# First version of a two-layer pre-activation group-norm and depthwise-conv kernel: banded fp16 matmuls, five hand-synchronised engine streams, dynamic loops over 32 channel groups

A Trainium2 kernel in raw Bass, reviewed for correctness before it was run.

## The reference

~~~python
import numpy as np
import jax
import jax.numpy as jnp
def _softmax(x, axis=-1):
    return jax.nn.softmax(x, axis=axis)
def _gelu(x):
    return jax.nn.gelu(x, approximate=True)
def _silu(x):
    return jax.nn.silu(x)
def _sigmoid(x):
    return jax.nn.sigmoid(x)
def _layernorm(x, axis=-1, eps=1e-05):
    m = jnp.mean(x, axis=axis, keepdims=True)
    v = jnp.var(x, axis=axis, keepdims=True)
    return (x - m) / jnp.sqrt(v + eps)
def _scatter_add(tgt, idx, src, axis=0):
    return tgt.at[idx].add(src)
def _segment_sum(src, seg, n):
    return jax.ops.segment_sum(src, seg, n)
kernel_name = 'mk_conv_preact_d2_conv_nchw192_r2_73b36b'
def setup_inputs(seed: int=0):
    np.random.seed(seed)
    _w = jnp.asarray
    def _rec_inputs():
        import jax
        import jax.numpy as jnp
        _gk = jax.random.key(seed)
        x = -0.0001836 + 1 * jax.random.normal(jax.random.fold_in(_gk, 1), (4, 96, 128, 128), jnp.float32)
        return x
    x = _rec_inputs()
    def _L0_conv_setup():
        import jax, jax.numpy as jnp
        import numpy as np
        B, C, H, W = (8, 96, 128, 128)
        def _dwconv(x, w, pad):
            return jax.lax.conv_general_dilated(x, w, window_strides=(1, 1), padding=[(pad, pad), (pad, pad)], dimension_numbers=('NCHW', 'OIHW', 'NCHW'), feature_group_count=x.shape[1])
        key = jax.random.key(seed)
        k1, k2, k3, k4, k5 = jax.random.split(key, 5)
        x = jax.random.normal(k1, (B, C, H, W), dtype=jnp.float32)
        w1 = jax.random.normal(k2, (C, 1, 1, 1), dtype=jnp.float32) * 0.1
        w3 = jax.random.normal(k3, (C, 1, 3, 3), dtype=jnp.float32) * 0.1
        w5 = jax.random.normal(k4, (C, 1, 5, 5), dtype=jnp.float32) * 0.1
        alpha = jax.random.normal(k5, (4,), dtype=jnp.float32)
        return {'x': x, 'w1': w1, 'w3': w3, 'w5': w5, 'alpha': alpha}
    _L0_conv_all = _L0_conv_setup()
    _L0_conv_in = {k: v for k, v in _L0_conv_all.items() if k in ('w1', 'w3', 'w5', 'alpha')}
    del _L0_conv_all
    def _L1_conv_setup():
        import jax, jax.numpy as jnp
        import numpy as np
        from jax import lax
        key = jax.random.key(seed)
        k1, k2, k3 = jax.random.split(key, 3)
        B, C, H, W = (16, 96, 64, 64)
        x = jax.random.normal(k1, (B, C, H, W), dtype=jnp.float32)
        fan_in = 9.0
        bound = 1.0 / np.sqrt(fan_in)
        w = jax.random.uniform(k2, (1, 1, 3, 3), jnp.float32, -bound, bound)
        b = jax.random.uniform(k3, (1,), jnp.float32, -bound, bound)
        return {'x': x, 'w': w, 'b': b}
    _L1_conv_all = _L1_conv_setup()
    _L1_conv_in = {k: v for k, v in _L1_conv_all.items() if k in ('w', 'b')}
    del _L1_conv_all
    return {'x': x, 'L0_conv_w1': _L0_conv_in['w1'], 'L0_conv_w3': _L0_conv_in['w3'], 'L0_conv_w5': _L0_conv_in['w5'], 'L0_conv_alpha': _L0_conv_in['alpha'], 'L1_conv_w': _L1_conv_in['w'], 'L1_conv_b': _L1_conv_in['b']}
def reference(x, L0_conv_w1, L0_conv_w3, L0_conv_w5, L0_conv_alpha, L1_conv_w, L1_conv_b):
    import jax
    import jax.numpy as jnp
    def _L0_conv_ref(x, w1, w3, w5, alpha):
        import jax, jax.numpy as jnp
        import numpy as np
        B, C, H, W = (8, 96, 128, 128)
        def _dwconv(x, w, pad):
            return jax.lax.conv_general_dilated(x, w, window_strides=(1, 1), padding=[(pad, pad), (pad, pad)], dimension_numbers=('NCHW', 'OIHW', 'NCHW'), feature_group_count=x.shape[1])
        out1 = _dwconv(x, w1, 0)
        out3 = _dwconv(x, w3, 1)
        out5 = _dwconv(x, w5, 2)
        return alpha[0] * x + alpha[1] * out1 + alpha[2] * out3 + alpha[3] * out5
    def _L1_conv_ref(x, w, b):
        import jax, jax.numpy as jnp
        import numpy as np
        from jax import lax
        B, C, H, W = x.shape
        xr = x.reshape(B * C, 1, H, W)
        y = lax.conv_general_dilated(xr, w, window_strides=(1, 1), padding=((1, 1), (1, 1)), dimension_numbers=('NCHW', 'OIHW', 'NCHW'))
        y = y + b[None, :, None, None]
        return y.reshape(B, C, H, W)
    def _gn(v, G=32, eps=1e-05):
        B_, C_, H_, W_ = v.shape
        g = v.reshape(B_, G, C_ // G, H_, W_)
        m = jnp.mean(g, axis=(2, 3, 4), keepdims=True)
        s = jnp.var(g, axis=(2, 3, 4), keepdims=True)
        return ((g - m) / jnp.sqrt(s + eps)).reshape(v.shape)
    def _ln_c(v, eps=1e-06):
        m = jnp.mean(v, axis=1, keepdims=True)
        s = jnp.var(v, axis=1, keepdims=True)
        return (v - m) / jnp.sqrt(s + eps)
    def _ln_t(v, eps=1e-05):
        m = jnp.mean(v, axis=-1, keepdims=True)
        s = jnp.var(v, axis=-1, keepdims=True)
        return (v - m) / jnp.sqrt(s + eps)
    def _to_tokens(v):
        B_, C_, H_, W_ = v.shape
        return v.reshape(B_, C_, H_ * W_).transpose(0, 2, 1)
    def _from_tokens(t, like):
        B_, C_, H_, W_ = like.shape
        return t.transpose(0, 2, 1).reshape(B_, C_, H_, W_)
    x = x + _L0_conv_ref(_gn(x), L0_conv_w1, L0_conv_w3, L0_conv_w5, L0_conv_alpha)
    x = x + _L1_conv_ref(_gn(x), L1_conv_w, L1_conv_b)
    return x
_drawn_inputs = setup_inputs
def setup_inputs(seed=0):
    import zlib
    import numpy as np
    out = dict(_drawn_inputs(seed))
    spreads = {}
    factors = {}
    for name, (base, spread) in spreads.items():
        noise = np.random.default_rng([zlib.crc32(name.encode()), seed]).standard_normal(out[name].shape)
        drawn = base * np.exp(spread * noise) if base else spread * noise
        out[name] = jnp.asarray(drawn.astype(out[name].dtype))
    for name, factor in factors.items():
        out[name] = (out[name] * factor).astype(out[name].dtype)
    return out
~~~

## The kernel

A first version; none has passed the check yet.

The kernel streams one group of three channels at a time, with image rows on partitions. Each depthwise convolution is a set of matmuls against banded Toeplitz matrices, built from a small DRAM scratch and reversed on GpSimd. Weights and normalised activations are split into fp16 high and low parts, scaled by powers of two, so that three fp16 products per tap give nearly fp32 accuracy. Layer 1 of group k, layer 2 of group k-1 and the statistics of group k+1 overlap on all five engines, with two parities of several buffers and counting semaphores between them.

~~~python
import concourse.bass as bass
from concourse import mybir
from contextlib import ExitStack
def preact_conv_stack(nc: bass.Bass, x: bass.AP, w1: bass.AP, w3: bass.AP, w5: bass.AP, alpha: bass.AP,
                      w_b: bass.AP, b_b: bass.AP, out: bass.AP):
    fp32 = mybir.dt.float32
    fp16 = mybir.dt.float16
    i32 = mybir.dt.int32
    ALU = mybir.AluOpType
    ACT = mybir.ActivationFunctionType
    AX = mybir.AxisListType
    NB, C, H, W = x.shape
    GROUPS = 32
    CG = C // GROUPS
    NU = GROUPS
    CH = NB * W
    K5 = 5
    PAD = K5 // 2
    WP = W + 2 * PAD
    NM = 2 * K5
    TOEP = 2 * H - 1
    NK = C + 1
    GN_EPS = 1e-5
    HALF = CG * W // 2
    G_SCALE = 256.0
    W_SCALE = 2.0 ** 14
    ctx = ExitStack()
    with ctx:
        def sb(name, shape, dt=fp32):
            return ctx.enter_context(nc.sbuf_tensor(name, shape, dt))
        def sem(name):
            return ctx.enter_context(nc.semaphore(name))
        diag_dram = nc.dram_tensor("diag_scratch", [NK, TOEP * NM], fp16, kind="Internal").ap()
        unscale_dram = nc.dram_tensor("unscale_scratch", [NK, 1], fp32, kind="Internal").ap()
        k_w1 = sb("k_w1", [NK, 1])
        k_w3 = sb("k_w3", [NK, 3, 3])
        k_w5 = sb("k_w5", [NK, K5, K5])
        k_alpha = sb("k_alpha", [NK, 4])
        kern = sb("kern", [NK, K5, K5])
        k_mid = sb("k_mid", [NK, 1])
        k_max = sb("k_max", [NK, 1])
        k_min = sb("k_min", [NK, 1])
        k_pow = sb("k_pow", [NK, 1])
        k_inv = sb("k_inv", [NK, 1])
        k_unscale = sb("k_unscale", [NK, 1])
        diag = sb("diag", [NK, TOEP, NM], fp16)
        unscale = sb("unscale", [H, NK])
        bias_b = sb("bias_b", [H, 1])
        ones_mean = sb("ones_mean", [H, H])
        ones_var = sb("ones_var", [H, H])
        eps_t = sb("eps_t", [H, 1])
        band3 = sb("band3", [H, H * NM], fp16)
        xt = sb("xt", [H, 2, NB, CG, W])
        band3_raw = sb("band3_raw", [H, H * NM], fp16)
        band_raw = sb("band_raw", [H, 2, CG, H * NM], fp16)
        band5 = sb("band5", [H, 2, CG, H * NM], fp16)
        x1 = sb("x1", [H, 2, NB, CG, W])
        gn_f = [sb(f"gn_f{s}", [H, NB, CG, W]) for s in "XY"]
        gn_hi = [sb(f"gn_hi{s}", [H, 2, NB, CG, WP], fp16) for s in "XY"]
        gn_lo = [sb(f"gn_lo{s}", [H, 2, NB, CG, WP], fp16) for s in "XY"]
        conv_b = sb("conv_b", [H, 2, CG, CH])
        out_t = sb("out_t", [H, 2, CG, CH])
        stats = [sb(f"stats{s}", [H, NB, 6]) for s in "XY"]
        mean = [sb(f"mean{s}", [H, NB]) for s in "XY"]
        dev = [sb(f"dev{s}", [H, NB, 2]) for s in "XY"]
        var = [sb(f"var{s}", [H, NB]) for s in "XY"]
        std = [sb(f"std{s}", [H, NB]) for s in "XY"]
        r0 = [sb(f"r0{s}", [H, NB]) for s in "XY"]
        nt = [sb(f"nt{s}", [H, 3, NB]) for s in "XY"]
        g_mul = [sb(f"g_mul{s}", [H, NB]) for s in "XY"]
        g_add = [sb(f"g_add{s}", [H, NB]) for s in "XY"]
        ps1 = ctx.enter_context(nc.psum_tensor("ps1", [H, CG, CH], fp32))
        ps2 = ctx.enter_context(nc.psum_tensor("ps2", [H, CG, CH], fp32))
        ps_s = [ctx.enter_context(nc.psum_tensor(f"ps_s{s}", [H, 512], fp32)) for s in "XY"]
        k_in = sem("k_in")
        k_zero = sem("k_zero")
        diag_zero = sem("diag_zero")
        k_step = sem("k_step")
        k_out = sem("k_out")
        c_in = sem("c_in")
        const_ready = sem("const_ready")
        pads_zero = sem("pads_zero")
        flipped = sem("flipped")
        flip3_done = sem("flip3_done")
        x_in = [sem(f"x_in{p}") for p in range(2)]
        band_in = [sem(f"band_in{p}") for p in range(2)]
        stored = [sem(f"stored{p}") for p in range(2)]
        conv_done = [sem("conv1_done"), sem("conv2_done")]
        evac1_done = sem("evac1_done")
        stats_done = [sem(f"stats_done{s}") for s in "XY"]
        mean_done = [sem(f"mean_done{s}") for s in "XY"]
        dev_done = [sem(f"dev_done{s}") for s in "XY"]
        var_done = [sem(f"var_done{s}") for s in "XY"]
        var_read = [sem(f"var_read{s}") for s in "XY"]
        std_done = [sem(f"std_done{s}") for s in "XY"]
        norm_step = [sem(f"norm_step{s}") for s in "XY"]
        g_mul_done = [sem(f"g_mul_done{s}") for s in "XY"]
        affine_ready = [sem(f"affine_ready{s}") for s in "XY"]
        gn_done = [sem(f"gn_done{s}") for s in "XY"]
        hi_done = [sem(f"hi_done{s}") for s in "XY"]
        lo_done = [sem(f"lo_done{s}") for s in "XY"]
        conv_b_done = sem("conv_b_done")
        out_done = sem("out_done")
        X, Y = 0, 1
        STEPS = 7
        block = ctx.enter_context(nc.Block())
        def over_slots(eng, slot):
            slot(0, 0)
            slot(1, 1)
            slot(2, 0)
            with eng.Fori(3, NU - 1, 2) as k:
                slot(k, 1)
                slot(k + 1, 0)
            slot(NU - 1, 1)
            slot(NU, 0)
        def first(k):
            return isinstance(k, int) and k == 0
        def last(k):
            return isinstance(k, int) and k == NU
        def early(k):
            return isinstance(k, int) and k < 2
        @block.sync
        def _(sp):
            sp.wait_ge(k_zero, 5)
            with nc.allow_non_contiguous_dma(reason="a few small weights"):
                sp.dma_start(k_w1[0:C, :], w1.rearrange("c a h w -> c (a h w)")).then_inc(k_in, 16)
                sp.dma_start(k_w3[0:C, :, :], w3.rearrange("c a h w -> c (a h) w")).then_inc(k_in, 16)
                sp.dma_start(k_w5[0:C, :, :], w5.rearrange("c a h w -> c (a h) w")).then_inc(k_in, 16)
                sp.dma_start(k_alpha[0:C, :], alpha.rearrange("(a n) -> a n", a=1).to_broadcast([C, 4])).then_inc(k_in, 16)
                sp.dma_start(k_w3[C:NK, :, :], w_b.rearrange("c a h w -> c (a h) w")).then_inc(k_in, 16)
                sp.dma_start(bias_b[:, :], b_b.rearrange("(a n) -> a n", a=1).to_broadcast([H, 1])).then_inc(c_in, 16)
            def load_x(k, p, c):
                sp.dma_start(xt[:, p, :, c, :], x[:, bass.ds(CG * k + c, 1), :, :].rearrange("b c h w -> h (b c) w"))\
                  .then_inc(x_in[p], 16)
            def load_band(k, p, c):
                row = diag_dram[bass.ds(CG * k + c, 1), :]
                sp.dma_start(band_raw[:, p, c, :], bass.AP(row.tensor, row.offset, [[NM, H], [1, H * NM]]))\
                  .then_inc(band_in[p], 16)
            for k in range(2):
                for c in range(CG):
                    load_x(k, k, c)
            sp.wait_ge(k_step, 12)
            sp.dma_start(diag_dram[:, :], diag[:, :, :].rearrange("k d m -> k (d m)")).then_inc(k_out, 16)
            sp.dma_start(unscale_dram[:, :], k_unscale[:, :]).then_inc(k_out, 16)
            sp.wait_ge(k_out, 32)
            for c in range(CG):
                load_band(0, 0, c)
            with nc.allow_non_contiguous_dma(reason="one value for each partition and kernel"):
                sp.dma_start(unscale[:, :], unscale_dram.rearrange("k a -> a k").to_broadcast([H, NK])).then_inc(c_in, 16)
            shared = diag_dram[C:NK, :]
            sp.dma_start(band3_raw[:, :], bass.AP(shared.tensor, shared.offset, [[NM, H], [1, H * NM]])).then_inc(c_in, 16)
            for c in range(CG):
                load_band(1, 1, c)
            def slot(k, p, loads=True):
                if not first(k):
                    for c in range(CG):
                        sp.wait_ge(out_done, CG * (k - 1) + c + 1)
                        sp.dma_start(out[:, bass.ds(CG * (k - 1) + c, 1), :, :].rearrange("b c h w -> h (b c) w"),
                                     out_t[:, 1 - p, c, :].rearrange("h (b w) -> h b w", b=NB))\
                          .then_inc(stored[1 - p], 16)
            def fetch(k, p):
                for c in range(CG):
                    sp.wait_ge(evac1_done, CG * k + c + 1)
                    load_x(k + 2, p, c)
                for c in range(CG):
                    sp.wait_ge(flipped, CG * k + c + 1)
                    load_band(k + 2, p, c)
            fetch(0, 0)
            with sp.Fori(1, NU - 3, 2) as k:
                fetch(k, 1)
                slot(k, 1)
                fetch(k + 1, 0)
                slot(k + 1, 0)
            fetch(NU - 3, 1)
            slot(NU - 3, 1)
            slot(NU - 2, 0)
            slot(NU - 1, 1)
            slot(NU, 0)
            for p in range(2):
                sp.wait_ge(stored[p], 16 * CG * NU // 2)
        @block.tensor
        def _(pe):
            def conv(which, k, p, c, taps):
                src_hi, src_lo, dst = gn_hi[which], gn_lo[which], (ps1, ps2)[which]
                band = band5[:, p, c, :] if which == X else band3[:, :]
                parts = [(t, m, src) for t in taps for m, src in ((t, src_hi), (t, src_lo), (K5 + t, src_hi))]
                for n, (t, m, src) in enumerate(parts):
                    mm = nc.tensor.matmul(dst[:, c, :], band[:, m::NM], src[:, p, :, c, t:t + W],
                                          start=(n == 0), stop=(n == len(parts) - 1))
                mm.then_inc(conv_done[which], 1)
            def mean_product(s, n):
                pe.wait_ge(stats_done[s], n + 1)
                nc.tensor.matmul(ps_s[s][:, 0:2 * NB], ones_mean[:, :],
                                 stats[s][:, :, :].rearrange("h b (e s) -> h b e s", e=2)[:, :, :, 1],
                                 start=True, stop=True).then_inc(mean_done[s], 1)
            def var_product(s, n):
                pe.wait_ge(dev_done[s], n + 1)
                nc.tensor.matmul(ps_s[s][:, 0:6 * NB], ones_var[:, :], stats[s][:, :, :].rearrange("h b s -> h (b s)"),
                                 start=True, stop=True).then_inc(var_done[s], 1)
            pe.wait_ge(const_ready, 3)
            pe.wait_ge(pads_zero, 8)
            mean_product(X, 0)
            var_product(X, 0)
            pe.wait_ge(flip3_done, 1)
            def slot(k, p):
                if not last(k):
                    pe.wait_ge(hi_done[X], NB * (k + 1))
                    pe.wait_ge(lo_done[X], k + 1)
                    for c in range(CG):
                        pe.wait_ge(flipped, CG * k + c + 1)
                        if not first(k):
                            pe.wait_ge(evac1_done, CG * (k - 1) + c + 1)
                        conv(X, k, p, c, range(K5))
                        if not (isinstance(k, int) and k == NU - 1):
                            if c == 0:
                                pe.wait_ge(var_read[X], k + 1)
                                mean_product(X, k + 1)
                            elif c == 1:
                                var_product(X, k + 1)
                for c in range(CG):
                    if not first(k):
                        if c == 0:
                            pe.wait_ge(hi_done[Y], NB * k)
                            pe.wait_ge(lo_done[Y], k)
                        if not early(k):
                            pe.wait_ge(conv_b_done, CG * (k - 2) + c + 1)
                        conv(Y, k - 1, 1 - p, c, range(1, K5 - 1))
                    if not last(k):
                        if c == 1:
                            if not first(k):
                                pe.wait_ge(var_read[Y], k)
                            mean_product(Y, k)
                        elif c == 2:
                            var_product(Y, k)
            over_slots(pe, slot)
        @block.scalar
        def _(act):
            act.wait_ge(const_ready, 3)
            def root(s, n):
                act.wait_ge(norm_step[s], STEPS * n + 3)
                nc.scalar.activation(std[s][:, :], var[s][:, :], ACT.Sqrt, bias=eps_t[:, 0:1]).then_inc(std_done[s], 1)
            def normalize(s, n, p, src):
                act.wait_ge(affine_ready[s], n + 1)
                if not first(n):
                    act.wait_ge(lo_done[s], n)
                if not early(n):
                    act.wait_ge(conv_done[s], CG * (n - 1))
                for b in range(NB):
                    nc.scalar.activation(gn_f[s][:, b, :, :], src[:, p, b, :, :], ACT.Identity,
                                         bias=g_add[s][:, b:b + 1], scale=g_mul[s][:, b:b + 1]).then_inc(gn_done[s], 1)
                    nc.scalar.activation(gn_hi[s][:, p, b, :, PAD:PAD + W], src[:, p, b, :, :], ACT.Identity,
                                         bias=g_add[s][:, b:b + 1], scale=g_mul[s][:, b:b + 1]).then_inc(hi_done[s], 1)
            root(X, 0)
            normalize(X, 0, 0, xt)
            act.wait_ge(c_in, 48)
            def slot(k, p):
                if not first(k):
                    root(Y, k - 1)
                    normalize(Y, k - 1, 1 - p, x1)
                if not last(k) and not (isinstance(k, int) and k == NU - 1):
                    root(X, k + 1)
                    normalize(X, k + 1, 1 - p, xt)
                if not first(k):
                    for c in range(CG):
                        act.wait_ge(conv_done[Y], CG * (k - 1) + c + 1)
                        if not early(k) and not (isinstance(k, int) and k < 3):
                            act.wait_ge(out_done, CG * (k - 3) + c + 1)
                        nc.scalar.activation(conv_b[:, 1 - p, c, :], ps2[:, c, :], ACT.Identity, bias=bias_b[:, 0:1],
                                             scale=unscale[:, C:NK]).then_inc(conv_b_done, 1)
            over_slots(act, slot)
        @block.vector
        def _(dve):
            for t in (k_w1[:, :], k_w3[:, :, :], k_w5[:, :, :], k_alpha[:, :]):
                nc.vector.memset(t, 0.0).then_inc(k_zero, 1)
            dve.wait_ge(k_zero, 4)
            nc.vector.memset(k_alpha[C:NK, 2:3], 1.0).then_inc(k_zero, 1)
            nc.vector.memset(ones_mean[:, :], 1.0 / (2 * H)).then_inc(const_ready, 1)
            nc.vector.memset(ones_var[:, :], 1.0 / (2 * H * HALF)).then_inc(const_ready, 1)
            nc.vector.memset(eps_t[:, :], GN_EPS).then_inc(const_ready, 1)
            for s in (X, Y):
                for part in (gn_hi, gn_lo):
                    for at in (0, PAD + W):
                        nc.vector.memset(part[s][:, :, :, :, at:at + PAD].rearrange("h p b c w -> h (p b c) w"), 0.0)\
                          .then_inc(pads_zero, 1)
            dve.wait_ge(k_in, 80)
            nc.vector.tensor_scalar(kern[:, :, :], k_w5[:, :, :], k_alpha[:, 3:4], None, ALU.mult).then_inc(k_step, 1)
            nc.vector.scalar_tensor_tensor(out=k_mid[:, :], in0=k_w1[:, :], scalar=k_alpha[:, 1:2], in1=k_alpha[:, 0:1],
                                           op0=ALU.mult, op1=ALU.add).then_inc(k_step, 1)
            dve.wait_ge(k_step, 2)
            nc.vector.scalar_tensor_tensor(out=kern[:, 1:4, 1:4], in0=k_w3[:, :, :], scalar=k_alpha[:, 2:3],
                                           in1=kern[:, 1:4, 1:4], op0=ALU.mult, op1=ALU.add).then_inc(k_step, 1)
            dve.wait_ge(k_step, 3)
            nc.vector.tensor_tensor(kern[:, 2, 2:3], kern[:, 2, 2:3], k_mid[:, :], ALU.add).then_inc(k_step, 1)
            dve.wait_ge(k_step, 4)
            nc.vector.tensor_reduce(k_max[:, :], kern[:, :, :], AX.XY, ALU.max)
            nc.vector.tensor_reduce(k_min[:, :], kern[:, :, :], AX.XY, ALU.min).then_inc(k_step, 1)
            dve.wait_ge(k_step, 5)
            nc.vector.scalar_tensor_tensor(out=k_pow[:, :], in0=k_min[:, :], scalar=-1.0, in1=k_max[:, :],
                                           op0=ALU.mult, op1=ALU.max).then_inc(k_step, 1)
            dve.wait_ge(k_step, 6)
            nc.vector.tensor_scalar(k_pow[:, :], k_pow[:, :], 2.0 ** -100, None, ALU.max).then_inc(k_step, 1)
            dve.wait_ge(k_step, 7)
            nc.vector.tensor_scalar(k_pow[:, :].bitcast(i32), k_pow[:, :].bitcast(i32), 0x7F800000, None,
                                    ALU.bitwise_and).then_inc(k_step, 1)
            dve.wait_ge(k_step, 8)
            nc.vector.reciprocal(k_inv[:, :], k_pow[:, :])
            nc.vector.tensor_scalar(k_unscale[:, :], k_pow[:, :], 1.0 / (W_SCALE * G_SCALE), None, ALU.mult)\
              .then_inc(k_step, 1)
            dve.wait_ge(k_step, 9)
            nc.vector.tensor_scalar(kern[:, :, :], kern[:, :, :], k_inv[:, 0:1], W_SCALE, ALU.mult, ALU.mult)\
              .then_inc(k_step, 1)
            dve.wait_ge(k_step, 10)
            dve.wait_ge(diag_zero, 1)
            mid = diag[:, H - 1 - PAD:H + PAD, :]
            nc.vector.tensor_copy(mid[:, :, 0:K5], kern[:, :, :]).then_inc(k_step, 1)
            dve.wait_ge(k_step, 11)
            nc.vector.tensor_tensor(mid[:, :, K5:NM], kern[:, :, :], mid[:, :, 0:K5], ALU.subtract).then_inc(k_step, 1)
            def row_stats(s, n, p, src):
                if s == X:
                    dve.wait_ge(x_in[p], 16 * CG * ((n - p) // 2 + 1) if isinstance(n, int) else 8 * CG * (n - p) + 16 * CG)
                else:
                    dve.wait_ge(evac1_done, CG * (n + 1))
                if not first(n):
                    dve.wait_ge(var_done[s], n)
                for b in range(NB):
                    st = nc.vector.bn_stats(stats[s][:, b, :], src[:, p, b, :, :].rearrange("h c w -> h (c w)"))
                st.then_inc(stats_done[s], 1)
            def deviations(s, n):
                halves = stats[s][:, :, :].rearrange("h b (e s) -> h b e s", e=2)[:, :, :, 1]
                dve.wait_ge(mean_done[s], n + 1)
                nc.vector.tensor_reduce(mean[s][:, :], ps_s[s][:, 0:2 * NB].rearrange("h (b e) -> h b e", e=2),
                                        AX.X, ALU.add).then_inc(norm_step[s], 1)
                dve.wait_ge(norm_step[s], STEPS * n + 1)
                nc.vector.tensor_tensor(dev[s][:, :, :], halves, mean[s][:, :].unsqueeze(2).to_broadcast([H, NB, 2]),
                                        ALU.subtract).then_inc(norm_step[s], 1)
                dve.wait_ge(norm_step[s], STEPS * n + 2)
                nc.vector.scalar_tensor_tensor(out=halves, in0=dev[s][:, :, :], scalar=float(HALF), in1=dev[s][:, :, :],
                                               op0=ALU.mult, op1=ALU.mult).then_inc(dev_done[s], 1)
            def variance(s, n):
                dve.wait_ge(var_done[s], n + 1)
                sums = ps_s[s][:, 0:6 * NB].rearrange("h (b e s) -> h b e s", e=2, s=3)[:, :, :, 1:3]
                nc.vector.tensor_reduce(var[s][:, :], sums, AX.XY, ALU.add).then_inc(norm_step[s], 1)
                dve.wait_ge(norm_step[s], STEPS * n + 3)
                nc.vector.tensor_scalar(nt[s][:, 0, :], var[s][:, :], GN_EPS, None, ALU.add).then_inc(var_read[s], 1)
            def affine(s, n):
                dve.wait_ge(std_done[s], n + 1)
                nc.vector.reciprocal(r0[s][:, :], std[s][:, :]).then_inc(norm_step[s], 1)
                dve.wait_ge(norm_step[s], STEPS * n + 4)
                nc.vector.tensor_tensor(nt[s][:, 1, :], r0[s][:, :], r0[s][:, :], ALU.mult).then_inc(norm_step[s], 1)
                dve.wait_ge(norm_step[s], STEPS * n + 5)
                nc.vector.tensor_tensor(nt[s][:, 2, :], nt[s][:, 1, :], nt[s][:, 0, :], ALU.mult).then_inc(norm_step[s], 1)
                dve.wait_ge(norm_step[s], STEPS * n + 6)
                nc.vector.tensor_scalar(nt[s][:, 2, :], nt[s][:, 2, :], -0.5 * G_SCALE, 1.5 * G_SCALE,
                                        ALU.mult, ALU.add).then_inc(norm_step[s], 1)
                dve.wait_ge(norm_step[s], STEPS * n + 7)
                if not first(n):
                    dve.wait_ge(hi_done[s], NB * n)
                nc.vector.tensor_tensor(g_mul[s][:, :], nt[s][:, 2, :], r0[s][:, :], ALU.mult).then_inc(g_mul_done[s], 1)
                dve.wait_ge(g_mul_done[s], n + 1)
                nc.vector.scalar_tensor_tensor(out=g_add[s][:, :], in0=mean[s][:, :], scalar=-1.0, in1=g_mul[s][:, :],
                                               op0=ALU.mult, op1=ALU.mult).then_inc(affine_ready[s], 1)
            def low_part(s, n, p):
                dve.wait_ge(hi_done[s], NB * (n + 1))
                if not early(n):
                    dve.wait_ge(conv_done[s], CG * (n - 1))
                nc.vector.tensor_tensor(gn_lo[s][:, p, :, :, PAD:PAD + W].rearrange("h b c w -> h (b c) w"),
                                        gn_f[s][:, :, :, :].rearrange("h b c w -> h (b c) w"),
                                        gn_hi[s][:, p, :, :, PAD:PAD + W].rearrange("h b c w -> h (b c) w"),
                                        ALU.subtract).then_inc(lo_done[s], 1)
            def evacuate(k, p, c):
                dve.wait_ge(conv_done[X], CG * k + c + 1)
                if not early(k):
                    dve.wait_ge(out_done, CG * (k - 2) + c + 1)
                nc.vector.scalar_tensor_tensor(
                    out=x1[:, p, :, c, :], in0=ps1[:, c, :].rearrange("h (b w) -> h b w", b=NB),
                    scalar=unscale[:, bass.ds(CG * k + c, 1)], in1=xt[:, p, :, c, :],
                    op0=ALU.mult, op1=ALU.add).then_inc(evac1_done, 1)
            row_stats(X, 0, 0, xt)
            deviations(X, 0)
            variance(X, 0)
            affine(X, 0)
            low_part(X, 0, 0)
            row_stats(X, 1, 1, xt)
            dve.wait_ge(c_in, 48)
            def slot(k, p):
                ahead = not last(k) and not (isinstance(k, int) and k == NU - 1)
                if not first(k):
                    variance(Y, k - 1)
                    affine(Y, k - 1)
                if not last(k):
                    evacuate(k, p, 0)
                if ahead:
                    deviations(X, k + 1)
                if not first(k):
                    low_part(Y, k - 1, 1 - p)
                if not last(k):
                    evacuate(k, p, 1)
                if ahead:
                    variance(X, k + 1)
                    affine(X, k + 1)
                if not last(k):
                    evacuate(k, p, 2)
                    row_stats(Y, k, p, x1)
                if ahead:
                    low_part(X, k + 1, 1 - p)
                if not last(k):
                    deviations(Y, k)
                if ahead and not (isinstance(k, int) and k == NU - 2):
                    row_stats(X, k + 2, p, xt)
            slot(0, 0)
            slot(1, 1)
            slot(2, 0)
            with dve.Fori(3, NU - 3, 2) as k:
                slot(k, 1)
                slot(k + 1, 0)
            slot(NU - 3, 1)
            slot(NU - 2, 0)
            slot(NU - 1, 1)
            slot(NU, 0)
        @block.gpsimd
        def _(pool):
            nc.gpsimd.memset(diag[:, :, :], 0.0).then_inc(diag_zero, 1)
            def reverse(dst, src):
                rows_out = src.bitcast(i32).rearrange("h (o m) -> h o m", m=NM // 2)[:, ::-1, :]
                return nc.gpsimd.tensor_copy(dst.bitcast(i32).rearrange("h (o m) -> h o m", m=NM // 2), rows_out)
            def reverse_unit(k, p):
                pool.wait_ge(band_in[p], 16 * CG * ((k - p) // 2 + 1) if isinstance(k, int) else 8 * CG * (k - p) + 16 * CG)
                for c in range(CG):
                    if not early(k):
                        pool.wait_ge(conv_done[X], CG * (k - 2) + c + 1)
                    reverse(band5[:, p, c, :], band_raw[:, p, c, :]).then_inc(flipped, 1)
            def residual_sum(k, p):
                for c in range(CG):
                    pool.wait_ge(conv_b_done, CG * k + c + 1)
                    if c == 0 and not early(k):
                        pool.wait_ge(stored[p], 16 * CG * ((k - p) // 2) if isinstance(k, int) else 8 * CG * (k - p))
                    nc.gpsimd.tensor_tensor(out_t[:, p, c, :].rearrange("h (b w) -> h b w", b=NB), x1[:, p, :, c, :],
                                            conv_b[:, p, c, :].rearrange("h (b w) -> h b w", b=NB),
                                            ALU.add).then_inc(out_done, 1)
            reverse_unit(0, 0)
            pool.wait_ge(c_in, 48)
            reverse(band3[:, :], band3_raw[:, :]).then_inc(flip3_done, 1)
            reverse_unit(1, 1)
            def slot(k, p):
                if isinstance(k, int) and k + 1 >= NU:
                    residual_sum(k - 1, 1 - p)
                else:
                    reverse_unit(k + 1, 1 - p)
                    residual_sum(k - 1, 1 - p)
            slot(1, 1)
            slot(2, 0)
            with pool.Fori(3, NU - 1, 2) as k:
                slot(k, 1)
                slot(k + 1, 0)
            slot(NU - 1, 1)
            slot(NU, 0)
_INS = ["x", "L0_conv_w1", "L0_conv_w3", "L0_conv_w5", "L0_conv_alpha", "L1_conv_w", "L1_conv_b"]
def kernel(**inputs):
    import numpy as _np
    import concourse.bacc as _bacc
    from concourse import mybir as _mybir
    from concourse.bass_utils import run_bass_kernel_spmd as _run
    nc = _bacc.Bacc("TRN2", target_bir_lowering=False, num_devices=1)
    arrays, args = {}, []
    for name in _INS:
        a = _np.ascontiguousarray(inputs[name])
        arrays[f"in_{name}_dram"] = a
        args.append(nc.dram_tensor(f"in_{name}_dram", a.shape, _mybir.dt.from_np(a.dtype), kind="ExternalInput").ap())
    args.append(nc.dram_tensor("out_0_dram", inputs["x"].shape, _mybir.dt.float32, kind="ExternalOutput").ap())
    preact_conv_stack(nc, *args)
    r = _run(nc, [arrays], core_ids=[0])
    return r.results[0]["out_0_dram"]
~~~

## The check

The check is the build for the chip, then a run in the instruction-level simulator with its race detector on. The run must end, and the outputs must be finite and agree with the reference within bounds. The ways it can end:

A. it passes
B. a data race: two accesses to the same memory (SBUF, PSUM or DRAM) that nothing orders, a PSUM bank conflict among them
C. a semaphore race: a wait that different increments can meet, or an increment or clear that is not ordered with a wait and can change what the wait sees
D. deadlock or hang: instructions wait on each other for ever, whether the build finds the cycle, the simulator stops, or the run times out
E. NaN or inf turns up in an output or on the way
F. wrong values: finite, but they differ from the reference by more than the check allows
G. a read of memory that was never written or still holds another tile's data, or an access out of bounds
H. the build refuses the kernel: no space, an operand or instruction that the hardware rules do not allow, or a check of the builder such as low-precision accumulation
I. the chip stops the program with an error

## The review, before the run

**Space.** The SBUF tensors come to about 130 KB per partition. PSUM is exactly eight banks: three for `ps1`, three for `ps2`, and one for each `ps_s`. No two accumulation groups are open in one bank at once.

**Trips.** `over_slots` covers 0, 1, 2, then 3..30, then 31 and 32. DVE's loop covers 3..28 and then four literal slots. SP's loop covers 1..28, and `fetch(29)` loads unit 31. Pool starts at slot 1, after two explicit `reverse_unit` calls. Parity equals k mod 2 throughout.

**DMA semaphores.** `x_in[p]` and `band_in[p]` receive 48 per unit and are awaited only at whole multiples of 48. Loads for unit k+2 are issued after `evac1_done` or `flipped` of unit k, which lies after the wait for unit k. Unit 31 waits for 768 of 768. `k_in` is awaited at 80 (five DMAs), `k_out` at 32 and `c_in` at 48. `stored[p]` ends at 16 units × 48 = 768. The loop form `8 * CG * (n - p) + 16 * CG` equals the integer form.

**Buffer reuse.**
- `xt`: reloaded after `evac1_done`. That follows `conv_done`, which follows `hi_done`, so ACT's reads are over.
- `x1`: `evacuate` waits `out_done` of unit k-2. Pool's sum there follows `conv_b_done`, which covers ACT's normalise.
- `gn_hi`, `gn_lo`: rewritten after `conv_done[s]` reaches `CG * (n - 1)`, meaning units up to n-2 are finished.
- `gn_f`: single copy, guarded by `lo_done`.
- `band5`: guarded by `conv_done[X]` of unit k-2.
- `conv_b`: guarded by `out_done` of unit k-3. `out_t` is guarded by `stored`.
- `ps1` and `ps2`: guarded per bank by `evac1_done` and `conv_b_done`.
- `ps_s`: `mean_product` waits `var_read`, and `var_product` waits `dev_done`, which follows DVE's read of the means.
- `g_mul`, `g_add`: rewritten after `hi_done` reaches `NB * n`.

**Same-engine dependencies.** `norm_step` rises by 2 + 1 + 4 = 7 per unit, matching `STEPS`. `k_step` reaches 12. Some writes carry no awaited increment of their own (`k_max`, the early `bn_stats`, `gn_f`, `nt[s][:, 0, :]`). Each is followed on its own engine by an instruction whose increment is awaited, and these queues complete in order.

**Deadlock.** PE slot k holds at `var_product(X, k + 1)` until DVE finishes `deviations(X, k + 1)`. Of PE's slot k, that needs only conv X(k, 0) and the mean product, both already issued. DVE's `evacuate(k, p, 0)` needs `out_done` of k-2, which is Pool slot k-1 and ACT slot k-1. Neither depends on DVE slot k. `row_stats(X, k + 2)` needs `fetch(k)`, which needs the evacuations made earlier in the same DVE slot. No cycle appears, and slots 0, 31 and 32 skip matching work on every engine.

**Layout.** Kernel rows sit at `diag` rows 125..129. After reversal, `band5[h, o, j]` is kern[h-o+2, j]. With two zero columns each side, `t:t + W` gives column w+t-2, which is right. The last `load_band` element is 127 + 127 = 254, in bounds. Scratch row 96 becomes the shared 3×3, through zeroed weights and alpha[2] = 1.

**Numerics.** Scaled weights stay below 2^15, inside fp16. Normalised values times 256 are about 1300. The dropped low × low product is near 2^-22 relative. Each `bn_stats` half has 192 elements, so HALF·dev² + M2 over 2·H·HALF is the variance. The Newton step is correct. The bias is added after unscaling.

**Uninitialised reads.** `diag` is fully cleared before the kernel rows go in. Pads are zeroed and awaited (`pads_zero`, 8). Only `ps_s` columns just written are read.

**Least trust.** The register-indexed scalar operand `unscale[:, bass.ds(CG * k + c, 1)]` is the only dynamic SBUF access. Close behind are `bass.AP(row.tensor, row.offset, ...)`, which rebuilds a pattern from a dynamic slice, and `(b c)`, which merges a size-one channel axis whose stride does not match. These depend on the builder. The int32 reversal with `[:, ::-1, :]` also needs a bit-exact GpSimd copy, which a same-dtype copy should be. Nothing in the code contradicts any of these.

Chances: A 62%, B 8%, C 3%, D 4%, E 2%, F 7%, G 2%, H 11%, I 1%.

Forecast: A

## The result

The version passed the check.

## Why

The build accepted the kernel, and the simulated run ended race-free and within bounds. No earlier try or run with a part left out is shown, so the reasons below come from reading the code. Every "would have" is not run.

**Residual into `x1`.** DVE rewrites `x1` for unit k where Pool read unit k-2. The order comes from `dve.wait_ge(out_done, CG * (k - 2) + c + 1)`. This wait bears real weight. Pool slot k-1 does `reverse_unit(k)` before `residual_sum(k - 2)`, so the `flipped` count behind `conv_done[X]` says nothing about that sum. One unit less would let DVE write under Pool's read.

**`out_t`.** `pool.wait_ge(stored[p], ...)` holds Pool back until the store has read the tile. Three stores of 16 make 48 per unit, and the loop form `8 * CG * (k - p)` gives the same number.

**Loop ends.** DVE peels four slots, 29 to 32. Slot 30 must skip `row_stats(X, k + 2, p, xt)`, since unit 32 does not exist. Had DVE used `over_slots`, slot 30 would sit inside the loop, where that test on an int cannot fire. It would wait for `x_in[0]` at 16 × 3 × 17 = 816, while sixteen even units give 768: a hang.

**`STEPS`.** `norm_step` rises once in each of seven instructions per unit. With 6, ACT's `STEPS * n + 3` in unit 1 would ask for 9, although that variance is written at 10. ACT could then read `var` too early.

**Statistics inside the PE stream.** PE places `var_product(X, k + 1)` between the convolutions of channels 1 and 2. DVE places `deviations(X, k + 1)` after `evacuate(k, p, 0)` and before `evacuate(k, p, 2)`. At this point each side therefore needs from the other only what the other has already issued. If `deviations` came after `evacuate(k, p, 2)`, DVE would wait for channel 2, which PE issues only after `dev_done`: a cycle.

**PSUM.** The tensors fill eight banks, and no two accumulation groups are open in one bank at once; the mean and variance products of one layer use their `ps_s` bank in turn. This meets the rule on the Trainium skill's page "PSUM — Partial Sum Buffer", under which a group's start clears the bits of its bank in the quadrants it writes.

**Doubled guards.** Several waits look redundant by reading. For example, `low_part(X, k)` follows `evacuate(k - 1, ., 2)` on DVE, so PE's `lo_done` wait already covers its `evac1_done` wait. Removing such a wait need not cause a fault.

**Geometry and numbers.** `diag` rows 125 to 129 hold the kernel rows. The reversed band gives kern[h-o+2], which is the reference's cross-correlation. `NM` is even, so ten fp16 values move as five int32 words. Masking with `0x7F800000` leaves a power of two, so the scaled weights stay below 2^15. The three fp16 products then leave out the low-by-low product, and rounding the low parts to fp16 can lose a little more.

The evidence does not settle how close the outputs came to the bound, nor which waits could go.

## On a chip

The simulator pass leaves open whether GpSimd's int32 `tensor_copy` moves the packed fp16 pairs bit for bit on a chip. The Trainium skill's page "GPSIMD Engine Reference" says the ordinary elementwise path computes in fp32 and names only a 32-bit integer add as exact; it does not say whether a same-dtype copy is exact. Speed on a chip is not shown either.

## The review in hindsight

The forecast was right. Two steps supported it: counting the DVE, SP and `over_slots` trips separately, and showing that, of PE's slot k, the `deviations(X, k + 1)` for which PE's `var_product(X, k + 1)` waits "needs only conv X(k, 0) and the mean product, both already issued". The builder doubts (dynamic scalar operand, rebuilt `bass.AP`, merged `(b c)`) were fairly left at a modest chance, and the pass closes them for this build.

There are small flaws. The review lists `nt[s][:, 0, :]` among writes with no awaited increment of their own, yet that instruction carries `var_read`, which PE awaits; only DVE's own later read relies on a following instruction. The reuse list also gives every guard equal weight. Separating those that alone hold an order (`out_done` before `evacuate`) from those already implied by another wait would have shown where a slip could hurt. The phrase "which a same-dtype copy should be" rests on expectation rather than on a quoted line.

## What to carry to other kernels

When engines run the same slots through differently peeled loops, count each engine's first and last trips, and compare the largest value each semaphore is asked for with the sum of its increments. For each reused buffer, find for every reader the wait, or chain of waits, that orders the new write after its last read; some other waits may only repeat an order already given. Where one engine's stream interleaves products that another engine feeds, check the issue order of both streams within one slot.
